# A change to a kernel

A Trainium2 kernel in raw Bass. Each change is traced through the code before it is run; then its result is given, and at the end why.

## The inputs

From the reference program:

~~~python
kernel_name = 'mk_decoder_postln_d1_seqx_r8_7a4528'
~~~

The reference program's inputs, by name, type and shape:

~~~text
x: float32 [4, 256, 512]
ctx_4096: float32 [4, 1601, 512]
L0_attn_wq: float32 [512, 6144]
L0_attn_wkv: float32 [512, 8256]
L0_attn_wo: float32 [4096, 512]
L0_xattn_Wq: float32 [512, 512]
L0_xattn_bq: float32 [512]
L0_xattn_Wk: float32 [512, 512]
L0_xattn_bk: float32 [512]
L0_ffn_w_gate: float32 [256, 512]
L0_ffn_s_wgate: float32 [256]
L0_ffn_w_up: float32 [256, 512]
L0_ffn_s_wup: float32 [256]
L0_ffn_w_down: float32 [512, 256]
L0_ffn_s_wdown: float32 [512]
L0_ffn_inv_gate: float32 [512]
L0_ffn_inv_up: float32 [512]
L0_ffn_inv_inter: float32 [256]
~~~

## The kernel

This version passes the check below. Parts that the changes do not touch are left out, as marked.

~~~python
from contextlib import ExitStack
import concourse.bass as bass
from concourse import mybir
ALU = mybir.AluOpType
ACT = mybir.ActivationFunctionType
F32 = mybir.dt.float32
F32R = mybir.dt.float32r
BF16 = mybir.dt.bfloat16
I32 = mybir.dt.int32
AX_X = mybir.AxisListType.X
P = 128
B, S, D = 4, 256, 512
T = B * S
TT = T // P
NT = S // P
DC = D // P
H, DH = 32, 128
HG = 4
NG = H // HG
# ... lines 20 to 23 left out
UNITS = HG * B
CTX = 1601
FTW = 402
FTC = 4
FNT = 13
SW = FNT * P
XSCALE = D ** -0.5
FT_PIECES = FTC * DC
PER_B = FNT + FT_PIECES
FI = 256
# ... lines 34 to 37 left out
RAW = 4
PRE_BLOCKS = 12
# ... lines 40 to 44 left out
N_PRE = len(PRE_PIECES)
N_IT = len(IT_PIECES)
LAST_PIECES = 6
W_PIECES = N_PRE + N_IT * (NG - 1) + LAST_PIECES
def piece_order():
    order = [(m, i, 0) for m, i in PRE_PIECES]
    for g in range(NG):
        order += [(m, i, g + a) for m, i, a, _ in IT_PIECES[:N_IT if g < NG - 1 else LAST_PIECES]]
    return order
def piece_count(m, i, g):
    local = [(a, b, c) for a, b, c, _ in IT_PIECES]
    if (m, i, 0) in local:
# ... lines 57 to 63 stand in the diff
PV_GROUPS = NT * PVG
class Chain:
    def __init__(self, engine, semaphore):
        self.engine, self.semaphore, self.base, self.n = engine, semaphore, 0, 0
    def start(self, base):
        self.base, self.n = base, 0
    def step(self, ins):
        self.n += 1
# ... lines 72 to 78 stand in the diff
            return ctx.enter_context(nc.sbuf_tensor(name, shape, dt))
        def sem(name):
            return ctx.enter_context(nc.semaphore(name))
        ring_hi = sb("ring_hi", [P, 16, 512], F32R)
        ring_lo = sb("ring_lo", [P, 16, 512], F32R)
        qkw = sb("qkw", [P, 2, 2, 2, 512], F32R)
        at = sb("at", [P, 2, HG, T], F32R)
# ... lines 86 to 98 stand in the diff
        def wv(part):
            return (ring_hi, ring_lo)[part][:, 0:4, :]
        def xt(part):
# ... lines 102 to 109 stand in the diff
        nmax = small[:, 24:32].rearrange("p (s q) -> p s q", s=4)
        bqc = small[:, 32:36]
        bkc = small[:, 36:40]
        qbias = small[:, 40:44]
        bqbk = small[:, 44:45]
        qkt_f = qkt[:, :, :, :].rearrange("p a b t -> p (a b t)")
        v_f = v[:, :, :].rearrange("p a b -> p (a b)")
# ... lines 117 to 133 stand in the diff
        qpt = qkw_f[:, 2048:4096].rearrange("p (h c t) -> p h c t", h=2, c=DC)
        inv_x = ppt[:, 0:2 * D].rearrange("p (w d) -> p w d", w=2)
        inv_i = ppt[:, 2 * D:2 * D + FI]
        s_gu = ppt[:, 2 * D + FI:2 * D + 3 * FI].rearrange("p (w i) -> p w i", w=2)
        s_dn = ppt[:, 2 * D + 3 * FI:2 * D + 3 * FI + D]
        stats = sb("stats", [P, B + 1, 2 * NT, 6], F32)
# ... lines 140 to 148 left out
        qsc = col[:, 18:30].rearrange("p (t w k) -> p t w k", t=2, w=3)
        neg_magic = col[:, 32:33]
        shift2 = col[:, 33:35]
        bank = [ctx.enter_context(nc.psum_tensor(f"bank{i}", [P, 512], F32)) for i in range(8)]
        pj, sc, tp, ob = bank[0:2], bank[2:4], bank[4:6], bank[6:8]
# ... lines 154 to 159 left out
        landed = [sem(f"landed{i}") for i in range(RAW)]
        w_hi = sem("w_hi")
        w_lo = sem("w_lo")
# ... lines 163 to 173 stand in the diff
        maxed = sem("maxed")
        biased = sem("biased")
        exped = sem("exped")
        inverted = sem("inverted")
# ... lines 178 to 183 stand in the diff
        rows_in = sem("rows_in")
        set_up = sem("set_up")
# ... lines 186 to 210 left out
        e_done = sem("e_done")
# ... lines 212 to 246 left out
                    k += 1
            return out
# ... lines 249 to 254 stand in the diff
            return [(wv if m == "v" else wo)(part)[:, i, :] for part in range(2)]
        def last_of(n, slot):
            return max(range(slot, n, RAW))
        def pieces_in(n, slot):
            return len(range(slot, n, RAW))
        def landed_count(b, k):
            slot = k % RAW
# ... lines 262 to 268 stand in the diff
            i, w = f_piece(k), 512 if k < FNT else FTW
# ... lines 270 to 275 stand in the diff
        wst = w_stream
        @block.sync
        def _(sp):
            for k in range(DC):
                sp.dma_start(v[:, k, :], xa_wq[:, k, :]).then_inc(ab_in[k], 16)
                sp.dma_start(v[:, 4 + k, :], xa_wk[:, k, :]).then_inc(ab_in[k], 16)
            for c in range(DC):
                sp.dma_start(qkt[:, c // 2, c % 2, :], x_cols[:, c, :]).then_inc(x_in[c], 16)
                if c < 2:
                    sp.dma_start(raw[:, c, :], wst[c]).then_inc(landed[c], 16)
            for p in range(2, RAW):
                sp.dma_start(raw[:, p, :], wst[p]).then_inc(landed[p], 16)
# ... lines 288 to 293 stand in the diff
                    sp.wait_ge(w_lo, N_IT * g + (N_PRE + k - RAW + 1))
                    sp.dma_start(raw[:, (N_PRE + k) % RAW, :], wst[N_IT * g + (N_PRE + k)])\
                      .then_inc(landed[(N_PRE + k) % RAW], 16)
# ... lines 297 to 305 stand in the diff
                    if first:
                        sp.wait_ge(x1_done, 2 * NT)
                    sp.wait_ge(c_done, NT * b + NT)
                    sp.dma_start(x1, acc[:, :, :].rearrange("p (b t) d -> p b t d", b=B)[:, b + 1])\
                      .then_inc(x1_rows, 16)
                for k in range(FNT if last else PER_B):
# ... lines 312 to 323 stand in the diff
                        sp.wait_ge(w_lo, PER_B * b + (N2 + k - RAW + 1))
                    else:
                        sp.wait_ge(w_lo, PER_B * b + (N2 - PER_B + last_of(PER_B, k) + 1))
                    if k < FNT:
                        sp.dma_start(raw[:, k % RAW, :], f_rows[b * FNT + k]).then_inc(landed[k % RAW], 16)
                    else:
                        sp.dma_start(raw[:, k % RAW, 0:FTW], f_cols[b * FT_PIECES + (FT_PIECES + f_piece(k))])\
                          .then_inc(landed[k % RAW], 16)
            context(0, False)
            with sp.Fori(1, B - 1) as b:
                context(b, False)
            context(B - 1, True)
# ... lines 336 to 344 stand in the diff
                pool.wait_ge(w_hi, count)
                pool.tensor_tensor(lo, raw[:, slot, :], hi.bitcast(F32), ALU.subtract).then_inc(w_lo, 1)
            for p, (m, i) in enumerate(PRE_PIECES):
                low(m, i, p % RAW, p + 1)
# ... lines 349 to 354 left out
            def low2(dst, slot, count):
                hi, lo = dst
                pool.wait_ge(w_hi, count)
                pool.tensor_tensor(lo, raw[:, slot, 0:hi.shape[1]], hi.bitcast(F32), ALU.subtract).then_inc(w_lo, 1)
            def smoothed(f, t):
                pool.wait_ge(xb_read, NT * f + (t + 1))
                if t == 1:
                    n, _, _ = g_use(f, 1)
                    pool.wait_ge(g_mm, n + 1)
                elif type(f) is int and f == B - 1:
                    n, _, _ = g_use(f - 1, 4)
                    pool.wait_ge(g_mm, n + 1)
                elif type(f) is int and f == 0:
                    pool.wait_ge(rows_in, 16)
                else:
# ... lines 370 to 381 stand in the diff
                smoothed(b - 1, 0)
                for k in range(n):
                    if k == 4:
                        smoothed(b - 1, 1)
                    low2(f_dst(k), k % RAW, PER_B * b + (N2 + k + 1))
# ... lines 387 to 392 left out
        def _(act):
            act.dma_start(ident[:, :], ident_in).then_inc(c_in, 16)
            act.dma_start(bqc, xa_bq).then_inc(c_in, 16)
            act.dma_start(bkc, xa_bk).then_inc(c_in, 16)
            for c in range(DC):
                act.wait_ge(x_in[c], 16)
                nc.scalar.copy(xt(0)[:, c, :], qkt[:, c // 2, c % 2, :]).then_inc(x_hi, 1)
            def high(m, i, slot, count):
                hi, _ = w_dst(m, i)
                act.wait_ge(landed[slot], count)
                nc.scalar.copy(hi, raw[:, slot, :]).then_inc(w_hi, 1)
            for p, (m, i) in enumerate(PRE_PIECES[:8]):
                high(m, i, p % RAW, 16 * (p // RAW + 1))
# ... lines 406 to 414 stand in the diff
                    p = k + 5
                    high(*PRE_PIECES[p], p % RAW, 16 * (p // RAW + 1))
            def high2(dst, slot, count):
                act.wait_ge(landed[slot], count)
# ... lines 419 to 426 stand in the diff
                splits = {s: k for k, (_, _, _, s) in enumerate(IT_PIECES[:LAST_PIECES if last else N_IT])}
                over = {"o": 0, "v": 0, "q3": 4, "k3": 4, "q0": 8, "k0": 8, "q1": 12, "k1": 12, "q2": 16, "k2": 16}
                for s in range(SLOTS + 1):
# ... lines 430 to 442 stand in the diff
                        h, b = i // B, i % B
                        nc.scalar.copy(at[:, 0, h, b * S:(b + 1) * S], ob[i % 2][:, 0:S]).then_inc(at_hi, 1)
                    i = s
                    if i < UNITS:
# ... lines 447 to 453 stand in the diff
                    if s in splits:
                        k = splits[s]
# ... lines 456 to 461 stand in the diff
                group(g, False)
            group(NG - 1, True)
            def fetch(b, ks):
                for k in ks:
                    if k < FNT:
                        act.wait_ge(b_mm, B_USES * b + (2 * (k // DC) + 2))
                    elif k >= 16:
                        act.wait_ge(pv_x, PV_GROUPS * b + NT * (f_piece(k) // 4 + 1))
                    else:
                        act.wait_ge(b_mm, B_USES * b + 2 * FTC)
                    high2(f_dst(k), k % RAW, landed_count(b, k))
# ... lines 473 to 479 stand in the diff
                    act.wait_ge(g_mm, n + 1)
                    nc.scalar.activation(qt8[:, w, :, :].rearrange("p c t -> p (c t)"), pj[g][:, :], ACT.Identity,
                                         bias=neg_magic).then_inc(g_free[g], 1)
            def transposed_inner(f, t):
                n, _, g = g_use(f, 6 + 2 * t)
                act.wait_ge(g_mm, n + 1)
                nc.scalar.activation(qit[:, :, :].rearrange("p c t -> p (c t)"), pj[g][:, 0:2 * P],
# ... lines 487 to 493 stand in the diff
                    nc.scalar.copy(x1t[:, 0, :, t * P:(t + 1) * P],
                                   ob[t][:, :].rearrange("p (c t) -> p c t", c=DC)).then_inc(x1t_hi, 1)
            def query_high(b, j):
                act.wait_ge(xq_mm, 4 * b + (3 + j))
                for o in range(2):
                    c = 2 * j + o
                    ins = nc.scalar.activation(qpt[:, 0, c, :], ob[j][:, o * S:(o + 1) * S], ACT.Identity,
                                               bias=qbias[:, c:c + 1])
                ins.then_inc(qp_hi, 1)
# ... lines 503 to 510 left out
            def exp_scores(b, t):
                act.wait_ge(xb_done, NT * b + (t + 1))
                nc.scalar.activation(xs[:, t, 0:CTX], xs[:, t, 0:CTX], ACT.Exp, bias=xbias[:, t:t + 1],
                                     scale=XSCALE, accum_out=xsum[:, t:t + 1]).then_inc(x_exp, 1)
            def probs_high(b, k, tail):
# ... lines 516 to 520 left out
                nc.scalar.copy(ptx[:, k % 2, 0, 0:w], bx[u % 4][:, 0:w]).then_inc(ptx_hi, 1)
            def x2_norm(b, t, tail=False):
                act.wait_ge(n_done, b + 1 + (t if tail else 0))
                nc.scalar.activation(x_bf[t], x2[:, t, :], ACT.Identity, bias=shift2[:, t:t + 1],
                                     scale=nt[:, B, 4, t:t + 1]).then_inc(xb_read, 1)
                act.wait_ge(xb_read, NT * b + (t + 1))
                nc.scalar.activation(x2[:, t, :], x2[:, t, :], ACT.Identity, bias=shift2[:, t:t + 1],
                                     scale=nt[:, B, 4, t:t + 1]).then_inc(x2_done, 1)
# ... lines 529 to 532 left out
            def round_(b, attend, ahead, ffn):
# ... lines 534 to 601 left out
                if attend:
# ... lines 603 to 613 left out
                            x2_norm(b, t)
                    else:
# ... lines 616 to 624 stand in the diff
            for t in range(NT):
                score_out(0, 0, t)
# ... lines 627 to 632 left out
        def _(dve):
# ... lines 634 to 637 left out
            dve.wait_ge(mask_set, 2)
            for c in range(DC):
# ... lines 640 to 658 stand in the diff
                                    dve.wait_ge(acc_in, 16)
                                nc.vector.tensor_tensor(acc[:, e[1], :], acc[:, e[1], :], pj[k % 2][:, :],
                                                        ALU.add).then_inc(acc_out, 1)
                    i = s - 3
                    if 0 <= i < UNITS:
                        h, b = i // B, i % B
                        dst = at[:, :, h, b * S:(b + 1) * S]
# ... lines 666 to 678 stand in the diff
                        nc.vector.reduce_max(nmax[:, i % 4, 0:1], sc[i % 2][:, 0:P], AX_X)
                        nc.vector.reduce_max(nmax[:, i % 4, 1:2], sc[i % 2][:, P:3 * P], AX_X).then_inc(maxed, 1)
                        dve.wait_ge(maxed, n)
                        nc.vector.tensor_scalar(nbias[:, i % 4, :], nmax[:, i % 4, :], -SCALE, None,
                                                ALU.mult).then_inc(biased, 1)
                        dve.wait_ge(exped, n)
                        nc.vector.reciprocal(rinv[:, i % 4, :], rsum[:, i % 4, :]).then_inc(inverted, 1)
# ... lines 686 to 692 stand in the diff
                        dve.wait_ge(acc_out, TT * (NG - 1) + 6)
                        first_norm(0)
                    if last and s == 19:
                        nc.vector.memset(neg_magic, -MAGIC).then_inc(set_up, 1)
                        nc.vector.memset(xs[:, :, CTX:SW], 0.0).then_inc(set_up, 1)
                        dve.wait_ge(acc_out, TT * NG)
            att, ffn_ = Chain(dve, a_step), Chain(dve, f_step)
# ... lines 700 to 747 left out
            def quant_tile(f, t):
                for w in range(2):
                    dve.wait_ge(smooth, 2 * NT * f + (2 * t + w + 1))
                    q = quantise(ffn_, xq[:, w, :], col[:, 50:51], qsc[:, t, w, 0:1], qsc[:, t, w, 1:2])
                    if w == 0:
                        ffn_.step(q)
                q.then_inc(q_done, 1)
# ... lines 755 to 776 stand in the diff
                ffn_.settle()
                if t == 1:
                    n, _, _ = g_use(f, 6)
                    dve.wait_ge(g_mm, n + 1)
                ffn_.step(nc.vector.tensor_tensor(in_xs, in_bf, inv_i, ALU.mult))
                ffn_.settle()
                quantise(ffn_, in_xs, col[:, 51:52], qsc[:, t, 2, 0:1], qsc[:, t, 2, 1:2]).then_inc(qi_done, 1)
            def residual_tile(f, t, ahead):
# ... lines 785 to 788 left out
                nc.vector.scalar_tensor_tensor(y, pj[g][:, :], qsc[:, t, 2, 0:1], s_dn, ALU.mult,
                                               ALU.mult).then_inc(g_free[g], 1)
# ... lines 791 to 816 left out
            def x1_low(b):
                for t in range(NT):
                    dve.wait_ge(x1t_hi, NT * b + (t + 1))
                    dst = x1t[:, :, :, t * P:(t + 1) * P]
                    nc.vector.tensor_tensor(dst[:, 1, :, :], ob[t][:, :].rearrange("p (c t) -> p c t", c=DC),
                                            dst[:, 0, :, :].bitcast(F32), ALU.subtract).then_inc(o_free[t], 1)
            def query_low(b, j):
                dve.wait_ge(qp_hi, 2 * b + (j + 1))
                for o in range(2):
                    c = 2 * j + o
                    ins = nc.vector.scalar_tensor_tensor(qpt[:, 1, c, :], ob[j][:, o * S:(o + 1) * S],
# ... lines 828 to 831 left out
                ins.then_inc(o_free[j], 1)
# ... lines 833 to 836 left out
            def row_max(t):
# ... lines 838 to 840 left out
                nc.vector.tensor_scalar(xbias[:, t:t + 1], mxa[:, t:t + 1], -XSCALE, None,
                                        ALU.mult).then_inc(xb_done, 1)
            def probs_low(b, k, tail):
# ... lines 844 to 846 left out
                nc.vector.tensor_tensor(ptx[:, k % 2, 1, 0:w], bx[u % 4][:, 0:w],
                                        ptx[:, k % 2, 0, 0:w].bitcast(F32), ALU.subtract).then_inc(ptx_lo, 1)
            def attended(b, t, tail):
# ... lines 850 to 854 left out
                nc.vector.scalar_tensor_tensor(x2[:, t, :], ob[t][:, :], xinv[:, t:t + 1], acc[:, NT * b + t, :],
                                               ALU.mult, ALU.add).then_inc(o_free[t], 1)
                dve.wait_ge(o_free[t], o_count(b, 1 if tail else 3))
                measure(ffn_, B, t, x2[:, t, :])
            def x2_shift(a, z):
                nc.vector.scalar_tensor_tensor(shift2[:, a:z], mv[:, B, a:z, 0], -1.0, nt[:, B, 4, a:z],
                                               ALU.mult, ALU.mult).then_inc(n_done, 1)
            def y_norm(f, tail):
                for t in range(NT):
                    norm(acc[:, NT * f + t, :], y_rows(tail)[:, t, :], B, NT + t).then_inc(y_done, 1)
# ... lines 865 to 978 left out
        def _(pe):
            def three(out_, lhs, rhs, steps, start=True, stop=True):
                n = len(steps) * 3
                k = 0
                for st in steps:
                    for a, b in ((0, 0), (0, 1), (1, 0)):
                        ins = nc.tensor.matmul(out_, lhs(a, st), rhs(b, st), start=start and k == 0,
                                               stop=stop and k == n - 1)
                        k += 1
                return ins
            wqn, wkn = v[:, 0:4, :], v[:, 4:8, :]
            for k in range(DC):
                pe.wait_ge(ab_in[k], 32)
                for c in range(DC):
                    ins = nc.tensor.matmul(bank[2 + c][:, :], wqn[:, k, c * P:(c + 1) * P], wkn[:, k, :],
                                           start=k == 0, stop=k == DC - 1)
                    if k == DC - 1:
                        ins.then_inc(a_mm, 1)
            pe.wait_ge(b_rep, 2 * DC)
            for k in range(DC):
                ins = nc.tensor.matmul(bank[6][:, :], bkb[:, 0, k, :], wqn[:, k, :], start=k == 0, stop=k == DC - 1)
            ins.then_inc(a_mm, 1)
# ... lines 1001 to 1004 left out
            for k in range(DC):
                ins = nc.tensor.matmul(bank[7][:, DC:DC + 1], bkb[:, 1, k, :], bkc[:, k:k + 1],
                                       start=k == 0, stop=k == DC - 1)
            ins.then_inc(a_mm, 1)
            def project(e, out_):
# ... lines 1010 to 1017 left out
                return three(out_, lambda p_, h: at[:, p_, h, e[1] * P:(e[1] + 1) * P],
                             lambda p_, h: wo(p_)[:, h, :], range(HG))
            def free_count(n):
                return n
            pe.wait_ge(x_lo, DC)
# ... lines 1023 to 1028 stand in the diff
                    pe.wait_ge(w_lo, 2)
# ... lines 1030 to 1036 stand in the diff
                    i = s - 2
                    if 0 <= i < UNITS:
# ... lines 1039 to 1047 stand in the diff
                        n = UNITS * g
                        local = 2 * (b // 2) + 2
                        pe.wait_ge(qkv_out, 24 * g + (local if h == 0 else PRE_BLOCKS + 4 * (h - 1) + local))
# ... lines 1051 to 1054 left out
                        nc.tensor.matmul(sc[s % 2][:, 0:P], q[:, 0:P], kk[:, 0:P], start=True, stop=True)
                        nc.tensor.matmul(sc[s % 2][:, P:3 * P], q[:, P:S], kk[:, :], start=True,
                                         stop=True).then_inc(s_mm, 1)
                    for k, e in plan[s]:
                        if k - 2 >= 0:
# ... lines 1060 to 1065 stand in the diff
                            if not first:
# ... lines 1067 to 1072 stand in the diff
                                pe.wait_ge(w_lo, piece_count("qk"[e[2]], e[1], gg))
                        elif e[0] == "v":
                            if e[1] == 0:
                                pe.wait_ge(w_lo, piece_count("v", 3, g + 1))
                        else:
                            if e[1] == 0:
                                pe.wait_ge(w_lo, piece_count("o", 3, g))
                            pe.wait_ge(at_lo, UNITS * g + (UNITS - B + e[1] // NT + 1))
                        project(e, pj[k % 2][:, :]).then_inc(proj, 1)
                    i = s - 2
# ... lines 1083 to 1096 stand in the diff
            with pe.Fori(1, NG - 1) as g:
                group(g, False, False)
# ... lines 1099 to 1104 left out
            def transpose_x1(b):
                for t in range(NT):
# ... lines 1107 to 1112 left out
                    for c in range(DC):
                        ins = nc.tensor.transpose(ob[t][:, c * P:(c + 1) * P], x1[:, t, c * P:(c + 1) * P],
# ... lines 1115 to 1120 stand in the diff
                for o in range(2):
                    c = 2 * j + o
                    ins = three(ob[j][:, o * S:(o + 1) * S], lambda p_, k: amat[:, p_, k, c * P:(c + 1) * P],
                                lambda p_, k: x1t[:, p_, k, :], range(DC))
                ins.then_inc(xq_mm, 1)
            def scores(b, c, t):
# ... lines 1127 to 1132 left out
                    pe.wait_ge(s_out, 2 * FTC * b + (u - 3))
                elif not first:
# ... lines 1135 to 1141 stand in the diff
                      lambda p_, k: (ring_hi, ring_lo)[p_][:, DC * c + k, 0:FTW], range(DC)).then_inc(b_mm, 1)
            def transpose_q(f, t):
                for w in range(2):
                    g = take(f, 3 * t + w)
                    pe.wait_ge(q_done, NT * f + (t + 1))
                    for c in range(DC):
                        ins = nc.tensor.transpose(g[:, c * P:(c + 1) * P], xq[:, w, c * P:(c + 1) * P], ident[:, :])
                    ins.then_inc(g_mm, 1)
            def products(f, t):
                g = take(f, 3 * t + 2)
                for w in range(2):
                    _, freed, k = g_use(f, 3 * t + w)
                    pe.wait_ge(g_free[k], freed + 1)
                for w in range(2):
                    for c in range(DC):
                        for part in range(2):
                            a = w * 1024 + c * FI
                            ins = nc.tensor.matmul(g[:, w * FI:(w + 1) * FI], qt8[:, w, c, :], wf[:, part, a:a + FI],
                                                   start=c == 0 and part == 0, stop=c == DC - 1 and part == 1)
                ins.then_inc(g_mm, 1)
            def transpose_inner(f, t):
                g = take(f, 6 + 2 * t)
                pe.wait_ge(qi_done, NT * f + (t + 1))
                for c in range(2):
                    ins = nc.tensor.transpose(g[:, c * P:(c + 1) * P], in_xs[:, c * P:(c + 1) * P], ident[:, :])
                ins.then_inc(g_mm, 1)
            def down(f, t):
                g = take(f, 7 + 2 * t)
                _, freed, k = g_use(f, 6 + 2 * t)
                pe.wait_ge(g_free[k], freed + 1)
                for c in range(2):
                    for part in range(2):
                        a = 2048 + c * D
                        ins = nc.tensor.matmul(g[:, :], qit[:, c, :], wf[:, part, a:a + D],
                                               start=c == 0 and part == 0, stop=c == 1 and part == 1)
                ins.then_inc(g_mm, 1)
            def transpose_p(b, k, tail):
# ... lines 1179 to 1185 left out
                for i in range(4 if m < PVG - 1 else 1):
                    a = (4 * m + i) * P
                    ins = nc.tensor.transpose(bx[k % 4][:, i * P:(i + 1) * P], xs[:, t, a:a + P], ident[:, :])
                ins.then_inc(b_mm, 1)
            def attend_rows(b, k, ahead):
                m, t = tile_group(k, not ahead)
                pe.wait_ge(ptx_lo, PV_GROUPS * b + (k + 1))
                if m == 0:
# ... lines 1194 to 1200 stand in the diff
                    ins = three(ob[t][:, :], lambda p_, s_: ptx[:, k % 2, p_, i * P:(i + 1) * P],
                                lambda p_, s_: (ring_hi, ring_lo)[p_][:, 4 * m + i, :], [0],
                                start=m == 0 and i == 0, stop=m == PVG - 1)
                ins.then_inc(pv_x, 1)
            def round_(b, attend, ahead, ffn):
# ... lines 1206 to 1247 left out
            pe.wait_ge(at_lo, UNITS * NG)
            pe.wait_ge(w_lo, W_PIECES)
# ... lines 1250 to 1261 left out
def kernel(x, ctx_4096, L0_attn_wq, L0_attn_wkv, L0_attn_wo, L0_xattn_Wq, L0_xattn_bq, L0_xattn_Wk, L0_xattn_bk,
# ... lines 1263 to 1276 left out
    w_stream = np.empty((W_PIECES, P, 512), np.float32)
# ... lines 1278 to 1290 left out
    arrays = {
        "x_rows": tiles(x2d),
        "x_cols": tiles(x2d.T),
        "w_stream": w_stream,
        "xa_wq": tiles(L0_xattn_Wq),
        "xa_wk": tiles(L0_xattn_Wk),
# ... lines 1297 to 1301 left out
        "ffn_w": np.ascontiguousarray(np.concatenate([gate_t, up_t, down_t], 1).transpose(1, 0, 2)),
        "ffn_rows": np.ascontiguousarray(np.broadcast_to(rows, (P, rows.size))),
        "ident_in": np.eye(P, dtype=np.float32),
    }
    nc = bacc.Bacc("TRN2", target_bir_lowering=False, num_devices=1)
# ... lines 1307 to 1312 stand in the diff
~~~

## The check

Each version is built for the chip and then run in the instruction-level simulator with its race detector on. The run must end, and the outputs must be finite and agree with the reference within bounds. A version can fail by a data race, a semaphore race, a deadlock, NaN or inf, wrong values, a read of memory that it has not written, or a refusal by the build. The simulator fills memory that was never written with NaN and refuses most reads of bytes that still belong to an earlier tile. The race detector takes semaphore waits and drains, with what follows from them, as order. Queue order serves between TensorE's matmuls and transposes, except in the row-tile case below; on another engine it does not order a compute instruction's write after an earlier compute instruction's read, whatever the distance. It also counts as data races, when nothing orders them, two engines on one PSUM bank and 32-partition quadrant, reads included; two matmuls from different row tiles of one tiling mode into one bank and quadrant; and two Pool instructions in which different Q7 cores both read or both write the same 16 partitions, the cores being counted from each operand's start partition. A wait on an engine's compute instruction covers its earlier compute instructions. Most reads of SBUF or PSUM bytes last written under another tensor's name are refused, padding included.

## Change 1, to the kernel above

~~~diff
--- before.py
+++ after.py
@@ -57,7 +57,9 @@
         return N_IT * g + N_PRE + local.index((m, i, 0)) + 1
     return N_IT * g + N_PRE - N_IT + local.index((m, i, 1)) + 1
 FFN_PIECES = 6
-N2 = W_PIECES + FT_PIECES + FFN_PIECES
+COLS_AHEAD = 12
+FIRST = FT_PIECES + DC
+N2 = W_PIECES + FIRST + FFN_PIECES
 G_USES = 10
 B_USES = 4 * FTC
 PVG = 4
@@ -72,7 +74,7 @@
         ins.then_inc(self.semaphore, 1)
     def settle(self):
         self.engine.wait_ge(self.semaphore, self.base + self.n)
-def build(nc, x_rows, x_cols, w_stream, xa_wq, xa_wk, xa_bq, xa_bk, f_cols, f_rows, ffn_w, ffn_rows, ident_in, out):
+def build(nc, x_rows, x_cols, w_stream, xa_wq, xa_wk, xa_bq, xa_bk, f_cols, f_rows, ffn_w, ffn_rows, ident_in, out, a_dram):
     ctx = ExitStack()
     with ctx:
         def sb(name, shape, dt):
@@ -86,13 +88,13 @@
         amat = sb("amat", [P, 2, DC, D], F32R)
         qt8 = sb("qt8", [P, 2, DC, P], F32R)
         qit = sb("qit", [P, 2, P], F32R)
+        pt_r = sb("pt_r", [P, 2, 2, S], F32R)
         acc = sb("acc", [P, TT, D], F32)
         qkt = sb("qkt", [P, 2, 2, T], F32)
         v = sb("v", [P, TT, HG * DH], F32)
         ppt = sb("ppt", [P, 2304], F32)
         raw = sb("raw", [P, RAW, 512], F32)
         ident = sb("ident", [P, P], F32)
-        mask = sb("mask", [P, P], F32)
         u_row = sb("u_row", [P, D], F32)
         small = sb("small", [P, 96], F32)
         bkb = ppt[:, 0:2 * DC * P].rearrange("p (w c m) -> p w c m", w=2, c=DC)
@@ -102,8 +104,11 @@
             return (ring_hi, ring_lo)[part][:, 4:12, :].rearrange("p (c a) t -> p c (a t)", c=DC)
         def wo(part):
             return (ring_hi, ring_lo)[part][:, 12:16, :]
-        prob = ppt[:, 0:4 * 384].rearrange("p (s k) -> p s k", s=4)
-        pt = ppt[:, 4 * 384:6 * 384].rearrange("p (s k) -> p s k", s=2)
+        prob = ppt[:, 0:3 * 384].rearrange("p (s k) -> p s k", s=3)
+        pt_half = [pt_r[:, w] for w in range(2)]
+        pt_tail = ppt[:, 3 * 384:3 * 384 + 2 * P].rearrange("p (s k) -> p s k", s=2)
+        mask = ppt[:, 2304 - P:2304]
+        v_half = [amat[:, w] for w in range(2)]
         nbias = small[:, 0:8].rearrange("p (s q) -> p s q", s=4)
         rsum = small[:, 8:16].rearrange("p (s q) -> p s q", s=4)
         rinv = small[:, 16:24].rearrange("p (s q) -> p s q", s=4)
@@ -117,17 +122,14 @@
         at_f = at[:, :, :, :].rearrange("p a b t -> p (a b t)")
         qkw_f = qkw[:, :, :, :, :].rearrange("p a b c d -> p (a b c d)")
         xs = qkt_f[:, 0:NT * SW].rearrange("p (t k) -> p t k", t=NT)
-        in_bf = qkt_f[:, NT * SW + 256:NT * SW + 384].bitcast(BF16)
-        in_xs = qkt_f[:, NT * SW + 384:NT * SW + 384 + FI]
+        in_xs = qkt_f[:, NT * SW + 256:NT * SW + 512]
+        junk = qkt_f[:, NT * SW + 512:NT * SW + 768].bitcast(BF16)
         x1 = v_f[:, 0:NT * D].rearrange("p (t d) -> p t d", t=NT)
         x2 = v_f[:, 2 * D:4 * D].rearrange("p (t d) -> p t d", t=NT)
         xq = v_f[:, 4 * D:6 * D].rearrange("p (w d) -> p w d", w=2)
-        gu2 = sb("gu2", [P, 2 * FI], F32)
-        gate = [v_f[:, 6 * D:6 * D + FI], v_f[:, 7 * D + FI:8 * D]]
-        up = [v_f[:, 6 * D + FI:7 * D], gu2[:, 0:FI]]
-        silu = [v_f[:, 7 * D:7 * D + FI], gu2[:, FI:2 * FI]]
-        junk = sb("junk", [P, D], BF16)
-        x_bf = [qkt_f[:, NT * SW:NT * SW + D // 2].bitcast(BF16), junk[:, :]]
+        gate, up, silu = (v_f[:, 6 * D + k * FI:6 * D + (k + 1) * FI] for k in range(3))
+        in_bf = v_f[:, 6 * D:6 * D + FI // 2].bitcast(BF16)
+        x_bf = [qkt_f[:, NT * SW:NT * SW + D // 2].bitcast(BF16), junk]
         wf = at_f[:, 0:2 * 3072].rearrange("p (h n) -> p h n", h=2)
         x1t = at_f[:, 6144:8192].rearrange("p (h c t) -> p h c t", h=2, c=DC)
         ptx = qkw_f[:, 0:2048].rearrange("p (s h n) -> p s h n", s=2, h=2)
@@ -163,11 +165,13 @@
         mask_set = sem("mask_set")
         b_rep = sem("b_rep")
         a_mm = sem("a_mm")
-        a_hi = sem("a_hi")
         a_out = sem("a_out")
+        b_out = sem("b_out")
+        a_saved = sem("a_saved")
         proj = sem("proj")
         pj_free = [sem(f"pj_free{i}") for i in range(2)]
         qkv_out = sem("qkv_out")
+        v_lo = sem("v_lo")
         acc_out = sem("acc_out")
         s_mm = sem("s_mm")
         masked = sem("masked")
@@ -178,6 +182,7 @@
         normed = sem("normed")
         t_mm = sem("t_mm")
         pt_out = sem("pt_out")
+        pt_lo = sem("pt_lo")
         pv_mm = sem("pv_mm")
         at_hi = sem("at_hi")
         at_lo = sem("at_lo")
@@ -249,6 +254,8 @@
         def qk_dst(h, j):
             a = (j // 2) * HALF
             return qkt[:, h % 2, j % 2, a:a + HALF]
+        def v_dst(t):
+            return v[:, t, :] if t % NT else v_half[0][:, t // NT, :]
         def w_dst(m, i):
             if m in "qk":
                 return [qkw[:, part, i % 2, "qk".index(m), :] for part in range(2)]
@@ -262,7 +269,7 @@
             ffn = pieces_in(FNT + FFN_PIECES, slot) - pieces_in(FNT, slot)
             if type(b) is int and b == 0 and k < FNT:
                 ffn = 0
-            return 16 * pieces_in(PER_B, slot) * b + 16 * ((W_PIECES + FT_PIECES) // RAW + ffn + k // RAW + 1)
+            return 16 * pieces_in(PER_B, slot) * b + 16 * ((W_PIECES + FIRST) // RAW + ffn + k // RAW + 1)
         def f_piece(k):
             return k if k < 16 else k - 16
         def f_dst(k):
@@ -270,6 +277,10 @@
             return ring_hi[:, i, 0:w], ring_lo[:, i, 0:w]
         def cols_dst(k):
             return ring_hi[:, k, 0:FTW], ring_lo[:, k, 0:FTW]
+        def first_dst(j):
+            if COLS_AHEAD <= j < COLS_AHEAD + DC:
+                return amat[:, 0, j - COLS_AHEAD, :], amat[:, 1, j - COLS_AHEAD, :]
+            return cols_dst(j if j < COLS_AHEAD else j - DC)
         def ffn_dst(i):
             return wf[:, 0, 512 * i:512 * (i + 1)], wf[:, 1, 512 * i:512 * (i + 1)]
         block = ctx.enter_context(nc.Block())
@@ -288,6 +299,9 @@
             for p in range(RAW, N_PRE):
                 sp.wait_ge(w_lo, p - RAW + 1)
                 sp.dma_start(raw[:, p % RAW, :], wst[p]).then_inc(landed[p % RAW], 16)
+            sp.wait_ge(a_out, DC)
+            sp.dma_start(a_dram.rearrange("c p n -> p c n"), acc[:, 0:DC, :]).then_inc(a_saved, 16)
+            sp.wait_ge(a_saved, 16)
             sp.dma_start(acc[:, :, :], x_rows).then_inc(acc_in, 16)
             def stream(g, n):
                 for k in range(n):
@@ -297,9 +311,13 @@
             with sp.Fori(0, NG - 1) as g:
                 stream(g, N_IT)
             stream(NG - 1, LAST_PIECES)
-            for k in range(FT_PIECES):
-                sp.wait_ge(w_lo, W_PIECES + k - RAW + 1)
-                sp.dma_start(raw[:, k % RAW, 0:FTW], f_cols[k]).then_inc(landed[k % RAW], 16)
+            for j in range(FIRST):
+                sp.wait_ge(w_lo, W_PIECES + j - RAW + 1)
+                if COLS_AHEAD <= j < COLS_AHEAD + DC:
+                    sp.dma_start(raw[:, j % RAW, :], a_dram[j - COLS_AHEAD]).then_inc(landed[j % RAW], 16)
+                else:
+                    k = j if j < COLS_AHEAD else j - DC
+                    sp.dma_start(raw[:, j % RAW, 0:FTW], f_cols[k]).then_inc(landed[j % RAW], 16)
             def context(b, last):
                 first = type(b) is int and b == 0
                 if not last:
@@ -312,12 +330,12 @@
                     if first and k == FNT:
                         for i in range(FFN_PIECES):
                             n = FNT + i
-                            sp.wait_ge(w_lo, W_PIECES + FT_PIECES + n - RAW + 1)
+                            sp.wait_ge(w_lo, W_PIECES + FIRST + n - RAW + 1)
                             sp.dma_start(raw[:, n % RAW, :], ffn_w[i]).then_inc(landed[n % RAW], 16)
                         sp.wait_ge(pv_mm, UNITS * NG)
                         sp.dma_start(ppt[:, :], ffn_rows).then_inc(rows_in, 16)
                     if first and k < FNT:
-                        sp.wait_ge(w_lo, W_PIECES + FT_PIECES + k - RAW + 1)
+                        sp.wait_ge(w_lo, W_PIECES + FIRST + k - RAW + 1)
                     elif first and k < FNT + RAW:
                         sp.wait_ge(w_lo, N2 + FNT - FFN_PIECES + last_of(FNT + FFN_PIECES, k % RAW) - FNT + 1)
                     elif k >= RAW:
@@ -336,9 +354,9 @@
             sp.wait_ge(out_done, 16 * B)
         @block.gpsimd
         def _(pool):
-            pool.memset(mask[:, :], 0.0).then_inc(mask_set, 1)
+            pool.memset(mask, 0.0).then_inc(mask_set, 1)
             pool.wait_ge(mask_set, 1)
-            pool.affine_select(out=mask[:, :], in_=mask[:, :], pattern=[[-1, P]], compare_op=ALU.is_ge,
+            pool.affine_select(out=mask, in_=mask, pattern=[[-1, P]], compare_op=ALU.is_ge,
                                fill=NEG, base=0, channel_multiplier=1).then_inc(mask_set, 1)
             def low(m, i, slot, count):
                 hi, lo = w_dst(m, i)
@@ -370,12 +388,12 @@
                     pool.wait_ge(y_done, NT * f)
                 for w in range(2):
                     pool.tensor_tensor(xq[:, w, :], x_bf[t], inv_x[:, w, :], ALU.mult).then_inc(smooth, 1)
-            for k in range(FT_PIECES):
-                low2(cols_dst(k), k % RAW, W_PIECES + k + 1)
+            for j in range(FIRST):
+                low2(first_dst(j), j % RAW, W_PIECES + j + 1)
             for k in range(FNT):
-                low2(f_dst(k), k % RAW, W_PIECES + FT_PIECES + k + 1)
+                low2(f_dst(k), k % RAW, W_PIECES + FIRST + k + 1)
             for i in range(FFN_PIECES):
-                low2(ffn_dst(i), (FNT + i) % RAW, W_PIECES + FT_PIECES + FNT + i + 1)
+                low2(ffn_dst(i), (FNT + i) % RAW, W_PIECES + FIRST + FNT + i + 1)
             for k in range(FNT, PER_B):
                 low2(f_dst(k), k % RAW, N2 + k + 1)
             def context(b, n):
@@ -406,9 +424,9 @@
                 if p == 1:
                     for c in range(DC):
                         act.wait_ge(a_mm, c + 1)
-                        nc.scalar.copy(amat[:, 0, c, :], bank[2 + c][:, :]).then_inc(a_hi, 1)
+                        nc.scalar.copy(acc[:, c, :], bank[2 + c][:, :]).then_inc(a_out, 1)
             for k in range(PRE_BLOCKS):
-                dst = qk_dst(0, k) if k < 4 else v[:, k - 4, :]
+                dst = qk_dst(0, k) if k < 4 else v_dst(k - 4)
                 act.wait_ge(proj, k + 1)
                 nc.scalar.copy(dst, pj[k % 2][:, :]).then_inc(qkv_out, 1)
                 if k in (3, 4):
@@ -419,8 +437,8 @@
                 nc.scalar.copy(dst[0], raw[:, slot, 0:dst[0].shape[1]]).then_inc(w_hi, 1)
             def first_columns(ks, blocks):
                 act.wait_ge(proj, IT_BLOCKS * (NG - 1) + PRE_BLOCKS + blocks)
-                for k in ks:
-                    high2(cols_dst(k), k % RAW, 16 * (W_PIECES // RAW + k // RAW + 1))
+                for j in ks:
+                    high2(first_dst(j), j % RAW, 16 * (W_PIECES // RAW + j // RAW + 1))
             early = {7: (0, 1), 8: (1, 2), 9: (2, 3), 10: (3, 4), 13: (4, 6), 14: (6, 8), 15: (8, 10), 16: (10, 12)}
             def group(g, last):
                 plan = numbered(last)
@@ -430,13 +448,14 @@
                     if s > 0:
                         for k, e in plan[s - 1]:
                             if e[0] != "o":
-                                dst = qk_dst(e[1], e[2]) if e[0] == "qk" else v[:, e[1], :]
+                                dst = qk_dst(e[1], e[2]) if e[0] == "qk" else v_dst(e[1])
                                 act.wait_ge(proj, IT_BLOCKS * g + (PRE_BLOCKS + k + 1))
                                 nc.scalar.copy(dst, pj[k % 2][:, :]).then_inc(qkv_out, 1)
                     i = s - 2
                     if 0 <= i < UNITS:
                         act.wait_ge(t_mm, UNITS * g + (i + 1))
-                        nc.scalar.copy(pt[:, i % 2, :], tp[i % 2][:, 0:384]).then_inc(pt_out, 1)
+                        nc.scalar.copy(pt_half[0][:, i % 2, :], tp[i % 2][:, 0:S])
+                        nc.scalar.copy(pt_tail[:, i % 2, :], tp[i % 2][:, S:S + P]).then_inc(pt_out, 1)
                     i = s - 3
                     if 0 <= i < UNITS:
                         act.wait_ge(pv_mm, UNITS * g + (i + 1))
@@ -447,7 +466,7 @@
                         act.wait_ge(biased, UNITS * g + (i + 1))
                         for q in range(NT):
                             a, z = (0, P) if q == 0 else (P, 3 * P)
-                            ins = nc.scalar.activation(prob[:, i % 4, a:z], sc[i % 2][:, a:z], ACT.Exp,
+                            ins = nc.scalar.activation(prob[:, i % 3, a:z], sc[i % 2][:, a:z], ACT.Exp,
                                                        bias=nbias[:, i % 4, q:q + 1], scale=SCALE,
                                                        accum_out=rsum[:, i % 4, q:q + 1])
                         ins.then_inc(exped, 1)
@@ -456,6 +475,8 @@
                         m, w, _, _ = IT_PIECES[k]
                         act.wait_ge(proj, IT_BLOCKS * g + (PRE_BLOCKS + over.get(f"{m}{w}", 0)))
                         high(m, w, (N_PRE + k) % RAW, 16 * (N_IT // RAW) * g + 16 * ((N_PRE + k) // RAW + 1))
+                    if last and s == 18:
+                        first_columns(range(COLS_AHEAD, COLS_AHEAD + DC), 12)
                     if last and s in early:
                         first_columns(range(*early[s]), 0 if s < 12 else 12)
             with act.Fori(0, NG - 1) as g:
@@ -473,7 +494,7 @@
             def ffn_weights(a, z):
                 for i in range(a, z):
                     slot = (FNT + i) % RAW
-                    high2(ffn_dst(i), slot, 16 * ((W_PIECES + FT_PIECES) // RAW + (FNT + i) // RAW + 1))
+                    high2(ffn_dst(i), slot, 16 * ((W_PIECES + FIRST) // RAW + (FNT + i) // RAW + 1))
             def transposed(f, t):
                 for w in range(2):
                     n, _, g = g_use(f, 3 * t + w)
@@ -487,7 +508,7 @@
                                      ACT.Identity, bias=neg_magic).then_inc(g_free[g], 1)
             def exp_gate(f, t):
                 act.wait_ge(gate_done, NT * f + (t + 1))
-                nc.scalar.activation(silu[t], gate[t], ACT.Exp, scale=-1.0).then_inc(e_done, 1)
+                nc.scalar.activation(silu, gate, ACT.Exp, scale=-1.0).then_inc(e_done, 1)
             def x1_high(b):
                 for t in range(NT):
                     act.wait_ge(xq_mm, 4 * b + (t + 1))
@@ -616,9 +637,9 @@
                         x2_norm(b, 0, True)
                 if ffn and (ahead or not attend):
                     store(f)
-            first_columns(range(12, 14), 20)
+            first_columns(range(16, 18), 20)
             x1_high(0)
-            first_columns(range(14, 16), 20)
+            first_columns(range(18, 20), 20)
             query_high(0, 0)
             query_high(0, 1)
             act.wait_ge(set_up, 2)
@@ -640,19 +661,23 @@
                 dve.wait_ge(x_hi, c + 1)
                 nc.vector.tensor_tensor(xt(1)[:, c, :], qkt[:, c // 2, c % 2, :], xt(0)[:, c, :].bitcast(F32),
                                         ALU.subtract).then_inc(x_lo, 1)
-            for c in range(DC):
-                dve.wait_ge(a_hi, c + 1)
-                nc.vector.tensor_tensor(amat[:, 1, c, :], bank[2 + c][:, :], amat[:, 0, c, :].bitcast(F32),
-                                        ALU.subtract).then_inc(a_out, 1)
             dve.wait_ge(a_mm, DC + 1)
-            nc.vector.tensor_copy(u_row[:, :], bank[6][:, :]).then_inc(a_out, 1)
+            nc.vector.tensor_copy(u_row[:, :], bank[6][:, :]).then_inc(b_out, 1)
             dve.wait_ge(a_mm, DC + 2)
-            nc.vector.tensor_copy(small[:, 40:45], bank[7][:, 0:DC + 1]).then_inc(a_out, 1)
+            nc.vector.tensor_copy(small[:, 40:45], bank[7][:, 0:DC + 1]).then_inc(b_out, 1)
+            def v_low(t, bank_, out_count):
+                dve.wait_ge(qkv_out, out_count)
+                nc.vector.tensor_tensor(v_half[1][:, t // NT, :], bank_[:, :], v_half[0][:, t // NT, :].bitcast(F32),
+                                        ALU.subtract).then_inc(v_lo, 1)
+            for k in range(4, PRE_BLOCKS, NT):
+                v_low(k - 4, pj[k % 2], k + 1)
             def group(g, last):
                 plan = numbered(last)
                 for s in range(SLOTS + 1):
                     if s > 0:
                         for k, e in plan[s - 1]:
+                            if e[0] == "v" and e[1] % NT == 0:
+                                v_low(e[1], pj[k % 2], 24 * g + (PRE_BLOCKS + k + 1))
                             if e[0] == "o":
                                 dve.wait_ge(proj, IT_BLOCKS * g + (PRE_BLOCKS + k + 1))
                                 if s == 25:
@@ -666,13 +691,18 @@
                         dve.wait_ge(at_hi, UNITS * g + (i + 1))
                         nc.vector.tensor_tensor(dst[:, 1, :], ob[i % 2][:, 0:S], dst[:, 0, :].bitcast(F32),
                                                 ALU.subtract).then_inc(at_lo, 1)
+                    i = s - 2
+                    if 0 <= i < UNITS:
+                        dve.wait_ge(pt_out, UNITS * g + (i + 1))
+                        nc.vector.tensor_tensor(pt_half[1][:, i % 2, :], tp[i % 2][:, 0:S],
+                                                pt_half[0][:, i % 2, :].bitcast(F32), ALU.subtract).then_inc(pt_lo, 1)
                     i = s
                     if i < UNITS:
                         n = UNITS * g + (i + 1)
                         sck = sc[i % 2][:, 0:4 * P].rearrange("p (j k) -> p j k", k=2 * P)
                         dve.wait_ge(s_mm, n)
                         for a in (0, 2 * P):
-                            ins = nc.vector.tensor_tensor(sc[i % 2][:, a:a + P], sc[i % 2][:, a:a + P], mask[:, :],
+                            ins = nc.vector.tensor_tensor(sc[i % 2][:, a:a + P], sc[i % 2][:, a:a + P], mask,
                                                           ALU.add)
                         ins.then_inc(masked, 1)
                         dve.wait_ge(masked, n)
@@ -686,7 +716,7 @@
                         dve.wait_ge(inverted, n)
                         for q in range(NT):
                             a, z = (0, P) if q == 0 else (P, 3 * P)
-                            ins = nc.vector.tensor_scalar(prob[:, i % 4, a:z], prob[:, i % 4, a:z],
+                            ins = nc.vector.tensor_scalar(prob[:, i % 3, a:z], prob[:, i % 3, a:z],
                                                           rinv[:, i % 4, q:q + 1], None, ALU.mult)
                         ins.then_inc(normed, 1)
                     if last and s == 18:
@@ -755,22 +785,22 @@
             def gate_up(f, t):
                 n, _, g = g_use(f, 2 + 3 * t)
                 dve.wait_ge(g_mm, n + 1)
-                nc.vector.scalar_tensor_tensor(gate[t], pj[g][:, 0:FI], qsc[:, t, 0, 0:1], s_gu[:, 0, :], ALU.mult,
+                nc.vector.scalar_tensor_tensor(gate, pj[g][:, 0:FI], qsc[:, t, 0, 0:1], s_gu[:, 0, :], ALU.mult,
                                                ALU.mult).then_inc(gate_done, 1)
-                nc.vector.scalar_tensor_tensor(up[t], pj[g][:, FI:2 * FI], qsc[:, t, 1, 0:1], s_gu[:, 1, :], ALU.mult,
+                nc.vector.scalar_tensor_tensor(up, pj[g][:, FI:2 * FI], qsc[:, t, 1, 0:1], s_gu[:, 1, :], ALU.mult,
                                                ALU.mult).then_inc(g_free[g], 1)
             def sigmoid(f, t):
                 dve.wait_ge(e_done, NT * f + (t + 1))
-                y = silu[t]
+                y = silu
                 ffn_.step(nc.vector.tensor_scalar(y, y, 1.0, None, ALU.add))
                 ffn_.settle()
                 ffn_.step(nc.vector.reciprocal(y, y))
             def inner_tile(f, t):
-                y = silu[t]
+                y = silu
                 ffn_.settle()
-                ffn_.step(nc.vector.tensor_tensor(y, y, gate[t], ALU.mult))
+                ffn_.step(nc.vector.tensor_tensor(y, y, gate, ALU.mult))
                 ffn_.settle()
-                ffn_.step(nc.vector.tensor_tensor(y, y, up[t], ALU.mult))
+                ffn_.step(nc.vector.tensor_tensor(y, y, up, ALU.mult))
                 ffn_.settle()
                 ffn_.step(nc.vector.tensor_scalar(in_bf, y, LIMIT, -LIMIT, ALU.min, ALU.max))
             def quant_inner(f, t):
@@ -1023,6 +1053,8 @@
             for k in range(PRE_BLOCKS):
                 if k >= 2:
                     pe.wait_ge(qkv_out, k - 1)
+                if k >= 6 and k % 2 == 0:
+                    pe.wait_ge(v_lo, (k - 4) // 2)
                 if k == 0:
                     pe.wait_ge(w_lo, 1)
                 if k == 1:
@@ -1030,7 +1062,8 @@
                 if k == 4:
                     pe.wait_ge(w_lo, 6)
                 project(("qk", 0, k) if k < 4 else ("v", k - 4), pj[k % 2][:, :]).then_inc(proj, 1)
-            pe.wait_ge(a_out, DC + 2)
+            pe.wait_ge(a_out, DC)
+            pe.wait_ge(b_out, 2)
             def group(g, last, first):
                 plan = numbered(last)
                 for s in range(SLOTS):
@@ -1039,9 +1072,9 @@
                         n = UNITS * g
                         pe.wait_ge(normed, n + (i + 1))
                         if i >= 2 or not first:
-                            pe.wait_ge(pt_out, n + (i - 1))
+                            pe.wait_ge(pt_lo, n + (i - 1))
                         for j, (a, d) in enumerate(((0, 0), (P, P), (2 * P, 2 * P))):
-                            ins = nc.tensor.transpose(tp[i % 2][:, d:d + P], prob[:, i % 4, a:a + P], ident[:, :])
+                            ins = nc.tensor.transpose(tp[i % 2][:, d:d + P], prob[:, i % 3, a:a + P], ident[:, :])
                         ins.then_inc(t_mm, 1)
                     if s < UNITS:
                         h, b = s // B, s % B
@@ -1060,6 +1093,8 @@
                             before = plan_of(plan, k - 2)
                             if before[0] == "o":
                                 pe.wait_ge(acc_out, 8 * g + (before[1] + 1))
+                            elif before[0] == "v" and before[1] % NT == 0:
+                                pe.wait_ge(v_lo, B * g + (B + before[1] // NT + 1))
                             else:
                                 pe.wait_ge(qkv_out, 24 * g + (PRE_BLOCKS + k - 1))
                         else:
@@ -1067,6 +1102,7 @@
                                 pe.wait_ge(acc_out, 8 * g + (k - 1))
                             else:
                                 pe.wait_ge(qkv_out, PRE_BLOCKS - 1 + k)
+                                pe.wait_ge(v_lo, B)
                         if e[0] == "qk":
                             if e[2] < 2:
                                 gg = g + 1 if e[1] == 0 else g
@@ -1083,14 +1119,15 @@
                     if 0 <= i < UNITS:
                         h, b = i // B, i % B
                         n = UNITS * g
-                        pe.wait_ge(pt_out, n + (i + 1))
+                        pe.wait_ge(pt_lo, n + (i + 1))
+                        pe.wait_ge(v_lo, B * g + (b + 1))
                         pe.wait_ge(qkv_out, 24 * g + (4 + 2 * b + 2))
                         if i >= 2 or not first:
                             pe.wait_ge(at_lo, n + (i - 1))
-                        nc.tensor.matmul(ob[i % 2][:, 0:S], v[:, 2 * b, h * DH:(h + 1) * DH],
-                                         pt[:, i % 2, 0:S], start=True, stop=False)
+                        three(ob[i % 2][:, 0:S], lambda p_, _: v_half[p_][:, b, h * DH:(h + 1) * DH],
+                              lambda p_, _: pt_half[p_][:, i % 2, :], [0], stop=False)
                         nc.tensor.matmul(ob[i % 2][:, P:S], v[:, 2 * b + 1, h * DH:(h + 1) * DH],
-                                         pt[:, i % 2, S:S + P], start=False, stop=True).then_inc(pv_mm, 1)
+                                         pt_tail[:, i % 2, :], start=False, stop=True).then_inc(pv_mm, 1)
             def plan_of(plan, k):
                 return next(e for entries in plan for kk, e in entries if kk == k)
             group(0, False, True)
@@ -1115,6 +1152,8 @@
                                                   ident[:, :])
                     ins.then_inc(xq_mm, 1)
             def queries(b, j):
+                if j == 0 and type(b) is int and b == 0:
+                    pe.wait_ge(w_lo, W_PIECES + COLS_AHEAD + DC)
                 if j == 0:
                     for t in range(NT):
                         pe.wait_ge(o_free[t], 1 if type(b) is int and b == 0 else o_count(b - 1, 1))
@@ -1135,7 +1174,7 @@
                     pe.wait_ge(ptx_lo, PV_GROUPS * b + (u - 3))
                 if t == 0:
                     if first:
-                        pe.wait_ge(w_lo, W_PIECES + DC * c + DC)
+                        pe.wait_ge(w_lo, W_PIECES + DC * c + DC + (DC if DC * c >= COLS_AHEAD else 0))
                     else:
                         pe.wait_ge(w_lo, PER_B * b + (N2 - PER_B + (16 + DC * c + DC if c < FTC - 1 else PER_B)))
                 three(bx[u % 4][:, 0:FTW], lambda p_, k: qpt[:, p_, k, t * P:(t + 1) * P],
@@ -1194,7 +1233,7 @@
                     pe.wait_ge(o_free[t], o_count(b, 2 if ahead else 0))
                 n = 4 if m < PVG - 1 else 1
                 if t == 0 and type(b) is int and b == 0:
-                    pe.wait_ge(w_lo, W_PIECES + FT_PIECES + 4 * m + n)
+                    pe.wait_ge(w_lo, W_PIECES + FIRST + 4 * m + n)
                 elif t == 0:
                     pe.wait_ge(w_lo, PER_B * b + (N2 + 4 * m + n))
                 for i in range(n):
@@ -1307,6 +1346,7 @@
     args = [nc.dram_tensor(n, arrays[n].shape, mybir.dt.from_np(arrays[n].dtype), kind="ExternalInput").ap()
             for n in _ARGS]
     out = nc.dram_tensor("out", [B, P, NT, D], F32, kind="ExternalOutput").ap()
-    build(nc, *args, out)
+    a_dram = nc.dram_tensor("a_dram", [DC, P, D], F32, kind="Internal").ap()
+    build(nc, *args, out, a_dram)
     got = run_bass_kernel_spmd(nc, [arrays], core_ids=[0]).results[0]["out"]
     return np.ascontiguousarray(np.asarray(got).transpose(0, 2, 1, 3)).reshape(B, S, D)
~~~

### Trace

1. The hunks, in order.
- Constants: `COLS_AHEAD = 12`, `FIRST = FT_PIECES + DC` = 20, and `N2` grows by 4.
- `build` gains `a_dram`. `pt_r` is new; `mask`, `gu2` and the tensor `junk` go.
- `prob` has 3 slots. `pt` is split into `pt_half` (F32R hi/lo) and `pt_tail`. `mask` moves into `ppt`, and `v_half` is laid over `amat`.
- `gate`, `up`, `silu` become single; `in_bf` lies on `gate`; `in_xs` and `junk` move in `qkt_f`.
- Semaphores: `a_hi` goes; `b_out`, `a_saved`, `v_lo`, `pt_lo` arrive.
- `v_dst` and `first_dst` are new; landed and `w_lo` counts use `FIRST`.
- SP saves A to DRAM and reloads it as pieces 12 to 15.
- ACT copies A into `acc`, splits the pt copy, and takes the A pieces at s = 18.
- DVE gains `v_low` and the pt low part. PE gains waits and a three-product PV.

2. Space. `pt_r` adds 2·2·256·4 = 4096 bytes. Removed: 512 + 2048 + 1024 = 3584. Growth is 512 bytes. Printed tensors: rings 65536, `qkw` 16384, `at` 32768, `amat` 16384, `qt8` 4096, `qit` 1024, `pt_r` 4096, `acc`, `qkt` and `v` 49152, `ppt` 9216, `raw` 8192, `ident` 512, `u_row` 2048, `small` 384, `stats` 480. The sum is 210272 of about 212992, the usable size the Trainium skill gives on its SBUF page. The remaining 2720 bytes must hold the left-out small tensors, so the total is not final, but 512 bytes is little.

3. Views. `NT*SW` = 3328. `x_bf[0]` takes 3328–3584, `in_xs` 3584–3840, `junk` 3840–4096, and `qkt_f` holds 4096 words. In `ppt`, `prob` ends at 1152, `pt_tail` is 1152–1408, `mask` 2176–2304, and `bkb` 0–1024. All are disjoint where they live together. The `ffn_rows` DMA overwrites `ppt` only after `sp.wait_ge(pv_mm, UNITS * NG)`, which follows every mask read through exped and normed. Closed.

4. Does saving A race the load of x? ACT writes `acc[:, c, :]` after `a_mm >= c+1`. SP waits `a_out >= 4`, issues the store, waits `a_saved >= 16`, then loads `acc`. The reload from `a_dram` is issued later by the same SP, after that wait. The full 16 means landed, as the Trainium skill states for DMA. PE waits `a_out >= 4` and `b_out >= 2` before banks 2 to 7 are reused. Closed.

5. Preamble v. Blocks k = 4..11; even k go to `v_half[0]`, bank pj[0]. `v_low(k - 4, pj[k % 2], k + 1)` waits for ACT's copy, so ACT and DVE do not read the bank together. PE at k = 6 waits `v_lo >= 1`, at k = 10 `v_lo >= 3`. The first group's k = 0 waits `qkv_out >= 11` and `v_lo >= 4`, covering block 10 in bank 0. Closed.

6. Group v. Iteration g makes tiles 0, 2, 4, 6 for g+1, bringing `v_lo` to 4g + 4 + t/2 + 1. The bank wait `B * g + (B + before[1] // NT + 1)` matches; PV of batch b waits `B * g + (b + 1)`. For g = 1, b = 0 that is 5, the first increment of iteration 0. Overwriting the old half: its readers on PE are the same PV instructions that read `v[:, 2b]` before, and the other reader is `v_low` on DVE, which PV follows through its `v_lo` wait. The new value is written after the same proj wait, and the low part after `qkv_out`. The slot plan is left out, but the order needed is that of the unchanged odd tiles, whose unit of the same b is the same PV. Closed.

7. Three prob slots. At slot s ACT writes `prob[s % 3]`, last used by unit s−3. ACT waited for `t_mm` of unit s−2 earlier in the same slot, which covers transposes of s−3; those waited for normed. At a group's end the drain slots wait for all `t_mm`. Closed.

8. pt halves. ACT copies unit s−2 into slot (s−2)%2, last read by PV of s−4; ACT waited `pv_mm` for s−4 in slot s−1. DVE writes the low half after `at_hi` of s−3, which follows `pv_mm` of s−3. DVE reads `tp` only after `pt_out`. PE reuses `tp[i % 2]` after `pt_lo >= n + i − 1`, unit i−2; for i = 0 in a later group that is unit 14, same bank. `pt_tail` shares the second copy's increment. Closed.

9. A cycle? DVE slot s waits `pt_out` of s−2, which needs PE's transposes in slot s, which need normed of s−2 from DVE slot s−2. ACT's `pv_mm` wait for s−3 needs PE slot s−1 and `pt_lo` of s−3 from DVE slot s−1. PE's block wait on `v_lo` needs ACT and DVE at the next slot, and neither needs PE's later PV of s−2 to get there. No cycle.

10. Reusing `amat`. At s = 18 ACT waits `pv_mm` for unit 15 before `first_columns(range(COLS_AHEAD, COLS_AHEAD + DC), 12)`, so no PV still reads it. Pool writes part 1 after `w_hi`. `queries(0, 0)` waits `w_lo >= W_PIECES + 16`. Piece j = 15 lands after `w_lo >= W + 12`, whose piece 11 is taken at s = 16. Order 12–15, 16–18, 18–20 follows SP's. The scores wait for c = 3 is W + 20, for c = 2 it is W + 12. `FIRST` = 20 keeps `j % RAW` in phase with the next 13 rows. Closed.

11. PV product. The three F32R matmuls write ob[0:256] with start on the first; the F32 matmul adds onto columns 128–255 of the same group. The bits are set there, so it accumulates. The operands are written as F32R by ACT and DVE. Closed on values; the printed lines show no builder rule on mixing the two.

12. Single `gate`, `up`, `silu`. Within one tile `in_bf` overwrites half of `gate` only after `y * gate` is settled, and ACT's read of `gate` is before `e_done`. Could tile 1's `gate_up` come before tile 0's `quant_inner` has read `in_bf`? PE's uses put `products(1)` (use 5) ahead of `transpose_inner(0)` (use 6), which permits either order on DVE. `round_` on DVE is left out and the diff does not alter it, so this cannot be closed. If tile 0 goes through `quant_inner` first, its `settle` orders the reads and `gate_done` orders ACT's write of `silu`. If not, tile 1's gate overwrites tile 0's.

13. Weighing. Every printed count, bank and overwrite closes. The riskiest new access is the reload of A over `v_half`, closed by ACT's wait on `pv_mm` for unit 15. The open doubt is the loss of per-tile `gate` buffers, which rests on the unseen DVE order and would show as wrong values or a race. The printed lines show no fault, so the forecast is a pass, with that reservation.

Verdict before the run: it passes the check (chance of passing: 64 in 100).

### Result

The version passed the check.

## Why change 1 passed

A near version failed with a data race:

~~~text
PsumBankConflict: PSUM bank conflict (core 0): PE WRITE(bank0) and the earlier DVE READ(bank0) both use PSUM bank 0, partitions 0-31, and nothing orders them: the earlier instruction is DVE instruction #18 and engine PE is only synchronized with DVE instructions through #17.
Prior Instruction I-2376 : DVE TensorTensor wait:S[qkv_out]>=11 out=[dt.float32r@amat_set+3584:[[4096, 128], [1, 512]]] in=[dt.float32@bank0_set:[[512, 128], [1, 512]], dt.float32@amat_set+1536:[[4096, 128], [1, 512]]] op=AluOpType.subtract  update:S[v_lo]++1
[cut]
~~~

From that version to this one:

~~~diff
--- before.py
+++ after.py
@@ -1103,4 +1103,5 @@
                             else:
                                 pe.wait_ge(qkv_out, PRE_BLOCKS - 1 + k)
+                                pe.wait_ge(v_lo, B)
                         if e[0] == "qk":
                             if e[2] < 2:
~~~

The easiest place to break is the handover from the preamble to the first group on bank 0. The change makes DVE a second reader of even `v` blocks. For k = 10, `v_low(k - 4, pj[k % 2], k + 1)` waits `qkv_out` >= 11 and then reads `pj[0]`. In the kernel before the change only ACT read that block, so `qkv_out` alone protected the bank. Now `qkv_out` >= 11 shows only that ACT has finished.

`pe.wait_ge(v_lo, B)` demands all four preamble increments, so the fourth `v_low` has finished reading before PE writes.

The near version lacks exactly that line. Its message names the DVE TensorTensor with `wait:S[qkv_out]>=11`, reading bank0 and amat offset 1536 (3·512, tile 6) and updating `v_lo`. PE was ordered only through DVE #17, consistent with the k = 10 wait `v_lo` >= 3; the read is #18. The PE write is likely the first group's k = 0 block, since the message does not print that instruction.

The rule is the check's: two engines on one PSUM bank and quadrant need an order. The Trainium skill's PSUM page gives the same hazard on the chip, a `PSUM_COLLISION`. A chip run is not run.

The trace in hindsight. The forecast was right. Step 5 decided it: it named `qkv_out >= 11` and `v_lo >= 4` as "covering block 10 in bank 0", and the second of these is the very wait the near version lacks. The recount agrees: 210272 bytes and 512 of growth in step 2, `v_lo` of 5 for g = 1 and b = 0 in step 6, unit 14 in step 8, W + 12 and W + 20 in step 10. Steps 2, 6 and 12 rested partly on left-out lines: the small tensors, the slot plan and the DVE `round_`. The pass settles, for the check, that the space suffices, that the mixed F32R and F32 accumulation of step 11 builds, and that the single `gate` of step 12 is not overwritten too early.

To carry over. When a change gives a PSUM bank a second reader on another engine, check every later PE write to that bank, the first write after a loop or phase boundary included, for a wait that covers the last reader's read, on its own semaphore or through what follows from another wait.
